# A change to a kernel

A Trainium2 kernel in raw Bass. Each change is traced through the code before it is run; then its result is given, and at the end why.

## The inputs

From the reference program:

~~~python
kernel_name = 'mk_seq_postln_d1_jaxref_r8_aa1f2b'
~~~

The reference program's inputs, by name, type and shape:

~~~text
L0_attn_x: float32 [1, 1024, 512]
L0_attn_Wq: float32 [512, 512]
L0_attn_Wkv: float32 [512, 256]
L0_attn_Wo: float32 [512, 512]
L0_attn_bo: float32 [512]
L0_ffn_gate_q: int32 [1792, 512]
L0_ffn_gate_absmax: float32 [14336]
L0_ffn_up_q: int32 [1792, 512]
L0_ffn_up_absmax: float32 [14336]
L0_ffn_down_q: int32 [512, 1792]
L0_ffn_down_absmax: float32 [14336]
~~~

## The kernel

This version passes the check below. Parts that the changes do not touch are left out, as marked.

~~~python
from contextlib import ExitStack
import numpy as np
import concourse.bass as bass
import concourse.mybir as mybir
F32, F32R, BF16, I32 = mybir.dt.float32, mybir.dt.float32r, mybir.dt.bfloat16, mybir.dt.int32
ALU, ACT, AX = mybir.AluOpType, mybir.ActivationFunctionType, mybir.AxisListType
P = 128
T, D, H, G = 1024, 512, 32, 8
HD = D // H
REP = H // G
KC = D // P
TT = T // P
HALF, NH = 512, T // 512
M = 1792
MT = M // P
BLOCK = 64
UNIT = 512
UNITS = 3 * MT
EPS = 1e-5
NEG = -3.0e38
SCALE = 1.0 / HD ** 0.5
Q_PART = (0, 0, 0, 1, 1, 2)
K_PART = (0, 1, 2, 0, 1, 0)
STACK = HD * len(Q_PART)
MROW = STACK
STACKM = STACK + 3
CODE = np.array([-1.0, -0.6961928009986877, -0.5250730514526367, -0.39491748809814453,
# ... lines 28 to 30 left out
ZERO_AT = 7
def hinges(side, starts):
    def fma(a, u, b):
        return np.float32(np.float64(a) * u + np.float64(b))
    def ulps(v, n):
        return (np.array([v], np.float32).view(np.int32) + np.int32(n)).view(np.float32)[0]
    want = {v: side * CODE[ZERO_AT + side * v] for v in range(1 + (8 if side > 0 else 7))}
    total, terms = {v: np.float32(0) for v in want}, []
    def search(v0):
        pts = [v for v in (v0, v0 + 1) if v in want]
        rest = [np.float64(want[v]) - np.float64(total[v]) for v in pts]
        slope = np.float32(rest[1] - rest[0] if len(pts) == 2 else 2 * rest[0])
        for da in sorted(range(-400, 401), key=abs):
            a = ulps(slope, da)
            for db in range(-3, 4):
                b = ulps(np.float32(rest[0] - np.float64(a) * v0), db) if v0 else np.float32(0)
                if (all(total[v] + max(fma(a, v, b), np.float32(0)) == want[v] for v in pts)
                        and all(fma(a, v, b) <= 0 for v in range(-8, v0))):
                    return a, b
        raise ValueError(v0)
    for v0 in starts:
        a, b = search(v0)
        terms.append((float(side * a), float(b)))
        for v in want:
            total[v] = total[v] + max(fma(a, v, b), np.float32(0))
    return terms
RIGHT, LEFT = hinges(1, (1, 3, 5, 7)), hinges(-1, (0, 2, 4, 6))
R0, R1, R2, R3, L1, L2, L3, L0 = range(8)
NLINE = 7
LINES = RIGHT + LEFT[1:]
SLOPE_L0 = LEFT[0][0]
LEAD = 12
MAX_TILES = [(i, kh, r) for i, kh in [(1, 0), (0, 0), (3, 0), (2, 0), (5, 1), (4, 1), (4, 0), (5, 0), (6, 0),
                                      (7, 0), (7, 1), (6, 1)] for r in range(REP)]
NMAX = len(MAX_TILES)
STEPS = [(qh, kt, pr) for qh in range(NH) for kt in range(4 * (qh + 1)) for pr in range(2)]
NST = len(STEPS)
NPV = NST // 2
TR_STEP = (NMAX - LEAD) // 2
EARLY_UNITS = 4
LOOP_UNITS = (2, 2, 1)
LATE = EARLY_UNITS + 2 * sum(LOOP_UNITS)
ATTN_UNITS = LATE + 6
NW = (UNITS - ATTN_UNITS) // 2
FREE = 1
def width(i, kh):
    return min(HALF, (i + 1) * P - kh * HALF)
def q_from(qh, kt):
    return max(qh * HALF, kt * P)
def build_program(nc, t):
    ctx = ExitStack()
    with ctx:
        base = (nc.sbuf_base + 63) // 64 * 64
        def at(name, kib, shape, dt):
            return nc.alloc_sbuf_tensor_at(name, shape, dt, offset=base + int(kib * 1024))
        xres = at("xres", 0, [P, TT, D], F32)
        ident_f = at("ident_f", 16, [P, P], F32)
# ... lines 88 to 109 left out
        E = 115
# ... lines 111 to 130 left out
        bo_all = at("bo_all", 204, [P, D], F32)
        gu_hi = at("gu_hi", E, [P, 2, 2 * UNIT], F32R)
        gu_lo = at("gu_lo", E + 8, [P, 2, 2 * UNIT], F32R)
        hid = at("hid", E + 16, [P, MT, T], F32)
        wd_hi = at("wd_hi", 46, [P, MT, D], F32R)
        WD_EARLY = 4
# ... lines 137 to 140 left out
        def wd_lo(j):
            return wd_lo_early[:, j, :] if j < WD_EARLY else wd_lo_rest[:, j - WD_EARLY, :]
        ps = nc.alloc_psum_tensor("ps", [P, 8, HALF], F32)
        B_MAX, B_CTX = (4, 5, 7), 6
        maxima_T = ps[0:32, B_MAX[2], 0:P]
        def sem(name):
            return ctx.enter_context(nc.semaphore(name))
        def sems(*names):
            return [sem(n) for n in names]
        xT_in = [sem(f"xT_in{k}") for k in range(KC)]
        w_in = [sem(f"w_in{k}") for k in range(KC)]
# ... lines 152 to 165 left out
        u_ready, line_ready, right_sum, left_pool, left_dve = sems("u_ready", "line_ready", "right_sum", "left_pool", "left_dve")
        dq_l0, dq_code, dq_w = sems("dq_l0", "dq_code", "dq_w")
        gu_hi_s, gu_lo_s = sems("gu_hi_s", "gu_lo_s")
        attn_out, ln_y, ln_st, ln_ag, ln_sd, ln_rs, ln_b, ln_x = sems(
            "attn_out", "ln_y", "ln_st", "ln_ag", "ln_sd", "ln_rs", "ln_b", "ln_x")
# ... lines 171 to 175 left out
        KQ = [("k", 0, 0), ("k", 0, 1)] + [("q", mt, hf) for mt in range(KC) for hf in range(NH)]
        NKQ = len(KQ)
        EARLY_FROM, EARLY_MAX = 7, 8
        def unit_slot(n):
            if isinstance(n, int) and n >= MT:
                return hid[:, (n - MT) // 2, (n - MT) % 2 * UNIT:((n - MT) % 2 + 1) * UNIT]
            return w_down[:, bass.ds(n, 1), :].rearrange("p a n -> p (a n)")
        def window_slot(j, which):
            return hid[:, bass.ds(j + (ATTN_UNITS - MT) // 2, 1), which * UNIT:(which + 1) * UNIT].rearrange(
                "p a n -> p (a n)")
        @block.sync
        def _(sp):
            def load_codes(n, buf=0, step=1):
                if step:
                    sp.wait_ge(u_ready, n - step + 1)
                sp.dma_start(codes[buf][:], t["codes"][bass.ds(n, 1), :, :].rearrange("a p n -> (a p) n")).then_inc(codes_in[buf], 16)
            def load_scales(n, buf=0, step=1):
                if step:
                    sp.wait_ge(dq_w, n - step + 1)
                sp.dma_start(scales[buf][:], t["scales"][bass.ds(n, 1), :, :].rearrange("a b n -> (a b) n").unsqueeze(1)
                             .to_broadcast([2, BLOCK, UNIT])).then_inc(scales_in[buf], 16)
            def load_queries(buf, g):
                for blk, part in enumerate(Q_PART):
                    sp.dma_start(q_stack[buf][HD * blk:HD * (blk + 1), :],
                                 t["q_scr"][part, bass.ds(g * REP * HD, REP * HD), :].rearrange(
                                     "(d r) t -> d (r t)", r=REP)).then_inc(stack_in[buf], 16)
            def load_keys(buf, g):
                for blk, part in enumerate(K_PART):
                    sp.dma_start(k_stack[buf][HD * blk:HD * (blk + 1), :],
                                 t["k_scr"][part, bass.ds(g * HD, HD), :]).then_inc(stack_in[buf], 16)
            def mrows(buf, g):
                sp.wait_ge(nm_all, g + 1)
                for c in range(3):
                    sp.dma_start(q_stack[buf][MROW + c:MROW + c + 1, :].rearrange("a (n q) -> a n q", q=P),
                                 neg_max[:, c, :]).then_inc(mrow_in, 16)
            def store_ctx(g, hf):
                sp.wait_ge(ctx_evac, NH * g + hf + 1 + FREE)
                sp.dma_start(t["ctx_scr"][bass.ds(g, 1), :, hf * HALF:(hf + 1) * HALF].rearrange("a p n -> (a p) n"),
                             ctx_raw[:, hf, :]).then_inc(ctx_stored[hf], 16)
            scr = t["ctx_scr"].rearrange("g (r two d) n -> (g r) two d n", two=2, d=HD)
# ... lines 216 to 237 left out
            for e, (which, mt, hf) in enumerate(KQ):
                sp.wait_ge(parts, e + 1)
                dst = t["k_scr"] if which == "k" else t["q_scr"]
                sp.dma_start(dst[:, mt * P:(mt + 1) * P, hf * HALF:(hf + 1) * HALF].rearrange("c p t -> p c t"),
                             qk_parts[:, e % 4, :, :]).then_inc(parts_stored[e % 4], 16)
# ... lines 243 to 267 left out
            sp.dma_start(bo_all[:], t["bo"].rearrange("(a n) -> a n", a=1).to_broadcast([P, D])).then_inc(bo_in, 16)
            def group(g, c, n, units):
                sp.wait_ge(st_ready, NST * g + 1)
                load_queries((c + 2) % 3, g + 2)
                load_keys((c + 2) % 3, g + 2)
                load_scales(n)
                load_codes(n + 1)
                store_ctx(g, 0)
                if units == 2:
                    load_scales(n + 1)
                    load_codes(n + 2)
                mrows((c + 1) % 3, g + 1)
                store_ctx(g, 1)
            with sp.Fori(0, 2) as it:
                for c in range(3):
                    group(it * 3 + c, c, it * sum(LOOP_UNITS) + EARLY_UNITS + sum(LOOP_UNITS[:c]), LOOP_UNITS[c])
            n = LATE
            load_ctx(0)
            load_scales(n)
# ... lines 287 to 313 left out
            with sp.Fori(0, TT) as tt:
                sp.wait_ge(ln_x, TT + tt + 1)
                sp.dma_start(t["out"][bass.ds(tt * P, P), :],
                             xres[:, bass.ds(tt, 1), :].rearrange("p a d -> p (a d)")).then_inc(out_s, 16)
            sp.wait_ge(out_s, 16 * TT)
        @block.gpsimd
        def _(pool):
# ... lines 321 to 330 left out
            N_CONSTS = 12
            def right_add(n, i, buf=0):
                pool.wait_ge(line_ready, n * NLINE + i + 2)
                if i:
                    pool.wait_ge(right_sum, n * 3 + i)
                pool.tensor_tensor(lines[buf][:, R0, :], lines[buf][:, R0, :], lines[buf][:, R1 + i, :],
                                   ALU.add).then_inc(right_sum, 1)
            def weight(n, out, buf, k):
                pool.wait_ge(dq_code, n + 1)
                pool.wait_ge(scales_in[buf], 16 * (k + 1))
                pool.tensor_tensor(out, lines[buf][:, L0, :], scales[buf][:], ALU.mult).then_inc(dq_w, 1)
            def unit(n, out):
                L = lines[0]
                for i in range(3):
                    right_add(n, i)
                pool.wait_ge(dq_l0, n + 1)
                for i, src in enumerate((L1, L2, L3)):
                    pool.wait_ge(line_ready, n * NLINE + i + 5)
                    if i:
                        pool.wait_ge(left_pool, n * 3 + i)
                    pool.tensor_tensor(L[:, L0, :], L[:, L0, :], L[:, src, :], ALU.add).then_inc(left_pool, 1)
                pool.wait_ge(right_sum, n * 3 + 3)
                pool.wait_ge(left_pool, n * 3 + 3)
                pool.tensor_tensor(L[:, L0, :], L[:, R0, :], L[:, L0, :], ALU.subtract).then_inc(dq_code, 1)
                weight(n, out, 0, n)
            def stage_v(buf, g):
                pool.tensor_copy(v_ones[buf][:, :, 0:HD], v_all[:, :, bass.ds(g * HD, HD)]).then_inc(v_staged, 1)
            for n in range(EARLY_UNITS - 1):
                unit(n, unit_slot(n))
# ... lines 360 to 362 left out
            unit(EARLY_UNITS - 1, unit_slot(EARLY_UNITS - 1))
            def group(g, c, n, count):
                pool.wait_ge(pv_done, NPV * g + 1)
                stage_v((c + 1) % 3, g + 1)
                for k in range(count):
                    unit(n + k, unit_slot(n + k))
            with pool.Fori(0, 2) as it:
                for c in range(3):
                    group(it * 3 + c, c, it * sum(LOOP_UNITS) + EARLY_UNITS + sum(LOOP_UNITS[:c]), LOOP_UNITS[c])
            group(6, 0, LATE, 2)
            for n in range(LATE + 2, ATTN_UNITS):
                if n == LATE + 4:
                    for hf in range(NH):
                        pool.wait_ge(ctx_stored[hf], 16 * (G + FREE))
# ... lines 377 to 388 left out
        def _(act):
            def line_pass(n, k, buf=0, prev=1):
                if k == 0:
                    act.wait_ge(u_ready, n + 1)
                    if prev:
                        act.wait_ge(dq_w, n + 1 - prev)
                a, b = LINES[k]
                act.activation(lines[buf][:, k, :], us[buf][:], ACT.Relu, bias=b, scale=a).then_inc(line_ready, 1)
            def unit(n, buf=0, prev=1):
                for k in range(NLINE):
                    line_pass(n, k, buf, prev)
            act.sem_inc(ctx_evac, FREE)
            for hf in range(NH):
                act.sem_inc(ctx_stored[hf], 16 * FREE)
            for kc in range(KC):
                act.wait_ge(xT_in[kc], 16)
                act.activation(xT_hi[:, kc, :], xT_raw[:, kc, :], ACT.Copy).then_inc(x_hi_s, 1)
                act.wait_ge(w_in[kc], 16)
                act.activation(w_hi[:, kc, :], w_raw[:, kc, :], ACT.Copy).then_inc(w_hi_s, 1)
            def high_part(e):
                act.wait_ge(proj, e + 1)
                if e >= 4:
                    act.wait_ge(parts_stored[e % 4], 16 * (e // 4))
                act.activation(qk_parts[:, e % 4, 0, :], ps[:, e % 4, :], ACT.Copy).then_inc(part_h, 1)
            def middle_part(e):
                act.wait_ge(part_r, e + 1)
                act.activation(qk_parts[:, e % 4, 1, :], resid[:, e % 2, :], ACT.Copy).then_inc(part_m, 1)
            for e in range(NKQ):
                high_part(e)
                if e not in (0, 4):
                    middle_part(e - 1)
                if e in (3, NKQ - 1):
                    middle_part(e)
                if e == 3:
                    for hf in range(NH):
                        act.wait_ge(v_proj, hf + 1)
                        act.activation(v_all[:, 4 * hf:4 * hf + 4, :], ps[:, 6 + hf, :], ACT.Copy).then_inc(v_ready, 1)
                    unit(0, prev=0)
                if e == 8:
                    unit(1)
            unit(2)
            act.wait_ge(wo_in, 16)
            act.activation(wo_hi[:], wo_raw[:], ACT.Copy).then_inc(wo_hi_s, 1)
            unit(3)
            def evac(g, hf):
                act.wait_ge(pv_done, NPV * g + (4 if hf == 0 else NPV))
                act.wait_ge(ctx_stored[hf], 16 * (g + FREE))
                act.activation(ctx_raw[:, hf, :], ps[:, B_CTX, :], ACT.Copy).then_inc(ctx_evac, 1)
            def split_ctx(ch):
                act.wait_ge(ctx_mul, ch + 1)
                act.activation(ctx_hi[:, ch, :], rsum_in[:], ACT.Copy).then_inc(ctx_hi_s, 1)
            def group(g, n, count, chunks=()):
                at_step = [5 + i for i in range(NLINE)] + [17 + i for i in range(NLINE)]
                for s, (qh, kt, pr) in enumerate(STEPS):
                    w = (qh + 1) * HALF - q_from(qh, kt)
                    act.wait_ge(st_ready, NST * g + s + 1)
                    if s >= 4:
                        act.wait_ge(pv_done, NPV * g + (s - 4) // 2 + 1)
                    act.activation(probs[:, s % 4, :, 0:w], ps[:, 2 * (s % 2):2 * (s % 2) + 2, 0:w], ACT.Exp,
                                   scale=SCALE).then_inc(exp_done, 1)
                    if s == 9:
                        evac(g, 0)
                    if s in at_step and at_step.index(s) < NLINE * count:
                        k = at_step.index(s)
                        line_pass(n + k // NLINE, k % NLINE)
                    for ch, step in chunks:
                        if s == step:
                            split_ctx(ch)
                evac(g, 1)
            with act.Fori(0, 2) as it:
                for c in range(3):
                    group(it * 3 + c, it * sum(LOOP_UNITS) + EARLY_UNITS + sum(LOOP_UNITS[:c]), LOOP_UNITS[c])
            group(6, LATE, 2, chunks=((0, 12),))
            group(7, LATE + 2, 2, chunks=((1, 4), (2, 16)))
            unit(LATE + 4)
            split_ctx(3)
            def std(n, slot):
                act.wait_ge(ln_ag, n + 1)
                act.activation(ln_std[:, slot, :], ln_mv[:, slot, 1:2], ACT.Sqrt, bias=eps[:]).then_inc(ln_sd, 1)
            def normalise(n, tt, slot):
                act.wait_ge(ln_b, n + 1)
                x_tt = xres[:, bass.ds(tt, 1), :].rearrange("p a d -> p (a d)")
                act.activation(x_tt, x_tt, ACT.Identity, bias=ln_nb[:, slot, :], scale=ln_rstd[:, slot, :]).then_inc(ln_x, 1)
            for tt in range(TT + 2):
                if tt < TT:
                    std(tt, tt % 4)
                if 1 <= tt <= TT:
                    normalise(tt - 1, tt - 1, (tt - 1) % 4)
                    if tt <= NLINE:
                        line_pass(LATE + 5, tt - 1)
                if tt >= 2:
                    act.wait_ge(x1T_ps, tt - 1)
                    act.activation(x1T_hi[:, :, (tt - 2) * P:(tt - 1) * P],
                                   ps[:, tt - 2, :].rearrange("p (c n) -> p c n", c=KC), ACT.Copy).then_inc(x1T_hi_s, 1)
            def silu(j, par):
                act.wait_ge(gate_up, 2 * j + 1)
                act.activation(hid[:, bass.ds(j, 1), :].rearrange("p a n -> p (a n)"),
                               ps[:, 4 * par:4 * par + 2, :].rearrange("p a n -> p (a n)"), ACT.Silu).then_inc(silu_s, 1)
            def window(j, par, first=False):
                n = 2 * j + ATTN_UNITS
                if first:
                    unit(n)
                act.wait_ge(gu_lo_s, j + 1)
                silu(j, par)
                if not first:
                    unit(n, 0, 2)
                unit(n + 1, 1, 0 if first else 2)
            window(0, 0, first=True)
            with act.Fori(1, NW - 3, 2) as j:
                window(j, 1)
                window(j + 1, 0)
            window(NW - 2, 1)
            window(NW - 1, 0)
            for j in range(NW, MT):
                act.wait_ge(gu_lo_s, j + 1)
                silu(j, j % 2)
                if j == NW:
                    act.wait_ge(dq_w, UNITS)
                half = MT // 2 * (j - NW)
                for i in range(half, min(half + MT // 2, MT)):
                    act.activation(wd_hi[:, i, :], w_down[:, i, :], ACT.Copy).then_inc(wd_hi_s, 1)
                if j == MT - 2:
                    act.wait_ge(hid_s, MT - 1)
                    act.activation(hid_hi[0][:, 0:MT - 1, :], hid[:, 0:MT - 1, 0:P], ACT.Copy).then_inc(hh_first, 1)
            def split_hidden(tt, par):
                act.activation(hid_hi[par][:], hid[:, :, bass.ds(tt * P, P)], ACT.Copy).then_inc(hh_s, 1)
            def out_tile(tt, par, more=True):
                if more:
                    act.wait_ge(down, tt + 1)
                    split_hidden(tt + 2, par)
                std(tt + TT, par)
                normalise(tt + TT, tt, par)
            act.wait_ge(hid_s, MT)
            act.activation(hid_hi[0][:, MT - 1, :], hid[:, MT - 1, 0:P], ACT.Copy).then_inc(hh_s, 1)
            split_hidden(1, 1)
            with act.Fori(0, TT - 3, 2) as tt:
                for par in range(2):
                    out_tile(tt + par, par)
            for par in range(2):
                out_tile(TT - 2 + par, par, more=False)
        @block.vector
        def _(dve):
            def u_of(n, buf, k, prev):
                dve.wait_ge(codes_in[buf], 16 * (k + 1))
                if prev:
                    dve.wait_ge(line_ready, (n + 1 - prev) * NLINE)
                    dve.wait_ge(dq_l0, n + 1 - prev)
                dve.tensor_scalar(us[buf][:], codes[buf][:], float(-ZERO_AT), None, ALU.add).then_inc(u_ready, 1)
            def first_left(n, buf, prev):
                dve.wait_ge(u_ready, n + 1)
                if prev:
                    dve.wait_ge(dq_w, n + 1 - prev)
                dve.tensor_scalar(lines[buf][:, L0, :], us[buf][:], SLOPE_L0, 0.0, ALU.mult, ALU.max).then_inc(dq_l0, 1)
            def make_u(n, prev=1):
                u_of(n, 0, n, prev)
                first_left(n, 0, prev)
            for b in range(3):
                dve.memset(k_stack[b][MROW:STACKM, :], 1.0).then_inc(k_ones, 1)
            for kc in range(KC):
                dve.wait_ge(x_hi_s, kc + 1)
                dve.tensor_tensor(xT_lo[:, kc, :], xT_raw[:, kc, :], xT_hi[:, kc, :].bitcast(F32), ALU.subtract).then_inc(x_lo_s, 1)
                dve.wait_ge(w_hi_s, kc + 1)
                dve.tensor_tensor(w_lo[:, kc, :], w_raw[:, kc, :], w_hi[:, kc, :].bitcast(F32), ALU.subtract).then_inc(w_lo_s, 1)
            make_u(0, prev=0)
            def residual(e):
                dve.wait_ge(part_h, e + 1)
                if e >= 2:
                    dve.wait_ge(parts, e - 1)
                dve.tensor_tensor(resid[:, e % 2, :], ps[:, e % 4, :], qk_parts[:, e % 4, 0, :], ALU.subtract).then_inc(part_r, 1)
            def low_part(e):
                dve.wait_ge(part_m, e + 1)
                dve.tensor_tensor(qk_parts[:, e % 4, 2, :], resid[:, e % 2, :], qk_parts[:, e % 4, 1, :],
                                  ALU.subtract).then_inc(parts, 1)
            def reduce(idx, k, buf):
                i, kh, r = MAX_TILES[k]
                n = width(i, kh)
                dve.wait_ge(max_scores, idx + 1)
                dst = row_max[:, buf, r * TT + i:r * TT + i + 1] if kh == 0 else row_max_hi[:, r, i - 4:i - 3]
                dve.reduce_max(dst, ps[:, B_MAX[k % 3], 0:n], AX.X).then_inc(max_done, 1)
            def combine(g, buf):
                dve.wait_ge(max_done, NMAX * g + NMAX)
                v = row_max[:, buf, :].rearrange("p (r i) -> p r i", r=REP)[:, :, 4:8]
                dve.tensor_tensor(v, v, row_max_hi[:], ALU.max).then_inc(max_all, 1)
            def negate(g, first=False):
                dve.wait_ge(max_T, g + 1)
                if not first:
                    dve.wait_ge(mrow_in, 48 * g)
                dve.tensor_scalar(neg_max[:, 0, :], maxima_T, -1.0, None, ALU.mult).then_inc(nm_h, 1)
                dve.wait_ge(nm_h, g + 1)
                dve.scalar_tensor_tensor(neg_max_f[:], maxima_T, -1.0, neg_max[:, 0, :], ALU.mult, ALU.subtract).then_inc(nm_r, 1)
                dve.wait_ge(nm_r, g + 1)
                dve.tensor_copy(neg_max[:, 1, :], neg_max_f[:]).then_inc(nm_m, 1)
                dve.wait_ge(nm_m, g + 1)
                dve.tensor_tensor(neg_max[:, 2, :], neg_max_f[:], neg_max[:, 1, :], ALU.subtract).then_inc(nm_all, 1)
            early = 0
            for e in range(NKQ):
                if e >= EARLY_FROM:
                    for _ in range(EARLY_MAX):
                        reduce(early, early, 0)
                        early += 1
                residual(e)
                if e not in (0, 4):
                    low_part(e - 1)
                if e in (3, NKQ - 1):
                    low_part(e)
                if e == 7:
                    make_u(1)
            for k in range(early, NMAX):
                reduce(k, k, 0)
                if k == early + 9:
                    make_u(2)
            combine(0, 0)
            negate(0, first=True)
            for k in range(LEAD):
                reduce(NMAX + k, k, 1)
            make_u(3)
            def invert_sums(ch):
                dve.wait_ge(sums_in, 16 * (ch + 1))
                dve.reciprocal(sums[:], sums[:]).then_inc(sums_inv, 1)
            def scale_ctx(ch):
                dve.wait_ge(ctx_loaded, 16 * (ch + 1))
                dve.wait_ge(rsum_loaded, 16 * (ch + 1))
                dve.tensor_tensor(rsum_in[:], ctx_in[:], rsum_in[:], ALU.mult).then_inc(ctx_mul, 1)
            def ctx_low(ch):
                dve.wait_ge(ctx_hi_s, ch + 1)
                dve.tensor_tensor(ctx_lo[:, ch, :], rsum_in[:], ctx_hi[:, ch, :].bitcast(F32), ALU.subtract).then_inc(ctx_lo_s, 1)
            def group(g, c, n, units, count=NMAX, before={}):
                for s in range(count):
                    k = (LEAD + s) % NMAX
                    if s in before:
                        before[s]()
                    if s == 9:
                        make_u(n)
                    if s == 31 and units == 2:
                        make_u(n + 1)
                    if s == 0:
                        dve.wait_ge(max_all, g + 1)
                    reduce(NMAX * (g + 1) + LEAD + s, k, (c + 1 + (LEAD + s) // NMAX) % 3)
                    if s == NMAX - LEAD - 1:
                        combine(g + 1, (c + 1) % 3)
                    if s == NMAX - LEAD + 1:
                        negate(g + 1)
                if count == NMAX - LEAD:
                    negate(g + 1)
            with dve.Fori(0, 2) as it:
                for c in range(3):
                    group(it * 3 + c, c, it * sum(LOOP_UNITS) + EARLY_UNITS + sum(LOOP_UNITS[:c]), LOOP_UNITS[c])
            group(6, 0, LATE, 2, count=NMAX - LEAD, before={
                8: lambda: invert_sums(0), 20: lambda: scale_ctx(0), 26: lambda: ctx_low(0)})
            invert_sums(1)
            make_u(LATE + 2)
            scale_ctx(1)
            dve.wait_ge(xres_in, 16)
            dve.wait_ge(bo_in, 16)
            dve.tensor_tensor(xres[:], xres[:], bo_all[:].unsqueeze(1).to_broadcast([P, TT, D]), ALU.add).then_inc(bo_added, 1)
            ctx_low(1)
            dve.wait_ge(wo_hi_s, 1)
            dve.tensor_tensor(wo_lo[:], wo_raw[:], wo_hi[:].bitcast(F32), ALU.subtract).then_inc(wo_lo_s, 1)
            invert_sums(2)
            scale_ctx(2)
            ctx_low(2)
            make_u(LATE + 3)
            def split_gate_up(j, par):
                slot = hid[:, bass.ds(j, 1), :].rearrange("p a n -> p (a n)")
                dve.wait_ge(dq_w, 2 * j + MT + 2)
                dve.tensor_copy(gu_hi[:, par, :], slot).then_inc(gu_hi_s, 1)
                dve.wait_ge(gu_hi_s, j + 1)
                dve.tensor_tensor(gu_lo[:, par, :], slot, gu_hi[:, par, :].bitcast(F32), ALU.subtract).then_inc(gu_lo_s, 1)
            dve.wait_ge(pv_done, NPV * G)
            split_gate_up(0, 0)
            invert_sums(3)
            split_gate_up(1, 1)
            make_u(LATE + 4)
            scale_ctx(3)
            ctx_low(3)
            def x_tile(tt):
                return xres[:, bass.ds(tt, 1), :].rearrange("p a d -> p (a d)")
            def ln_sum(n, tt, src):
                dve.tensor_tensor(x_tile(tt), src, x_tile(tt), ALU.add).then_inc(ln_y, 1)
            def ln_statistics(n, tt, slot):
                dve.wait_ge(ln_y, n + 1)
                dve.bn_stats(ln_stats[:, slot % 2, :], x_tile(tt)).then_inc(ln_st, 1)
            def ln_variance(n, slot):
                dve.wait_ge(ln_st, n + 1)
                dve.bn_aggr(ln_mv[:, slot, :], ln_stats[:, slot % 2, :]).then_inc(ln_ag, 1)
            def ln_inverse(n, slot):
                dve.wait_ge(ln_sd, n + 1)
                dve.reciprocal(ln_rstd[:, slot, :], ln_std[:, slot, :]).then_inc(ln_rs, 1)
            def ln_bias(n, slot):
                dve.wait_ge(ln_rs, n + 1)
                dve.scalar_tensor_tensor(ln_nb[:, slot, :], ln_mv[:, slot, 0:1], -1.0, ln_rstd[:, slot, :],
                                         ALU.mult, ALU.mult).then_inc(ln_b, 1)
            dve.wait_ge(bo_added, 1)
            for tt in range(TT + 3):
                if tt < TT:
                    dve.wait_ge(attn_out, tt + 1)
                    ln_sum(tt, tt, ps[:, tt, :])
                if 1 <= tt <= TT:
                    ln_inverse(tt - 1, (tt - 1) % 4)
                if tt < TT:
                    if tt >= 4:
                        dve.wait_ge(ln_x, tt - 3)
                    ln_statistics(tt, tt, tt % 4)
                if 1 <= tt <= TT:
                    ln_bias(tt - 1, (tt - 1) % 4)
                if tt < TT:
                    ln_variance(tt, tt % 4)
                if tt == 0:
                    make_u(LATE + 5)
                if tt >= 3:
                    dve.wait_ge(x1T_hi_s, tt - 2)
                    dve.tensor_tensor(x1T_lo[:, :, (tt - 3) * P:(tt - 2) * P],
                                      ps[:, tt - 3, :].rearrange("p (c n) -> p c n", c=KC),
                                      x1T_hi[:, :, (tt - 3) * P:(tt - 2) * P].bitcast(F32), ALU.subtract).then_inc(x1T_lo_s, 1)
            def hidden_product(j, par):
                dve.wait_ge(gate_up, 2 * j + 2)
                dve.wait_ge(silu_s, j + 1)
                slot = hid[:, bass.ds(j, 1), :].rearrange("p a n -> p (a n)")
                dve.tensor_tensor(slot, slot, ps[:, 4 * par + 2:4 * par + 4, :].rearrange("p a n -> p (a n)"),
                                  ALU.mult).then_inc(hid_s, 1)
            def left_sum(n, buf, i, done):
                dve.wait_ge(line_ready, n * NLINE + i + 5)
                if i:
                    dve.wait_ge(left_dve, done + i)
                else:
                    dve.wait_ge(dq_l0, n + 1)
                dve.tensor_tensor(lines[buf][:, L0, :], lines[buf][:, L0, :], lines[buf][:, L1 + i, :],
                                  ALU.add).then_inc(left_dve, 1)
            def code_of(n, buf, done):
                dve.wait_ge(left_dve, done + 3)
                dve.wait_ge(right_sum, n * 3 + 3)
                dve.tensor_tensor(lines[buf][:, L0, :], lines[buf][:, R0, :], lines[buf][:, L0, :],
                                  ALU.subtract).then_inc(dq_code, 1)
            def window(j, par, first=False, last=False):
                n = 2 * j + ATTN_UNITS
                if not first:
                    hidden_product(j, par)
                    split_gate_up(j + 2, par)
                for i in range(3):
                    left_sum(n, 0, i, 6 * j)
                code_of(n, 0, 6 * j)
                if first:
                    hidden_product(j, par)
                    split_gate_up(j + 2, par)
                if not last:
                    u_of(n + 2, 0, j + ATTN_UNITS + 1, 2)
                first_left(n + 1, 1, 0 if first else 2)
                for i in range(3):
                    left_sum(n + 1, 1, i, 6 * j + 3)
                code_of(n + 1, 1, 6 * j + 3)
                if not last:
                    first_left(n + 2, 0, 2)
                    u_of(n + 3, 1, j + 1, 2)
            u_of(ATTN_UNITS, 0, ATTN_UNITS, 1)
            first_left(ATTN_UNITS, 0, 1)
            u_of(ATTN_UNITS + 1, 1, 0, 0)
            window(0, 0, first=True)
            with dve.Fori(1, NW - 3, 2) as j:
                window(j, 1)
                window(j + 1, 0)
            window(NW - 2, 1)
            window(NW - 1, 0, last=True)
            def down_low(j):
                dve.wait_ge(wd_hi_s, j + 1)
                dve.tensor_tensor(wd_lo(j), w_down[:, j, :], wd_hi[:, j, :].bitcast(F32), ALU.subtract).then_inc(wd_lo_s, 1)
            def hidden_low(tt, par):
                dve.wait_ge(hh_s, tt + 1)
                dve.tensor_tensor(hid_lo[par][:], hid[:, :, bass.ds(tt * P, P)], hid_hi[par][:].bitcast(F32),
                                  ALU.subtract).then_inc(hl_s, 1)
            hidden_product(NW, NW % 2)
            split_gate_up(NW + 2, NW % 2)
            for j in range(WD_EARLY):
                down_low(j)
            hidden_product(NW + 1, (NW + 1) % 2)
            dve.wait_ge(hh_first, 1)
            dve.tensor_tensor(hid_lo[0][:, 0:MT - 1, :], hid[:, 0:MT - 1, 0:P],
                              hid_hi[0][:, 0:MT - 1, :].bitcast(F32), ALU.subtract).then_inc(hl_first, 1)
            hidden_product(NW + 2, (NW + 2) % 2)
            for j in range(WD_EARLY, WD_EARLY + 2):
                down_low(j)
            dve.wait_ge(hh_s, 1)
            dve.tensor_tensor(hid_lo[0][:, MT - 1, :], hid[:, MT - 1, 0:P],
                              hid_hi[0][:, MT - 1, :].bitcast(F32), ALU.subtract).then_inc(hl_s, 1)
            for j in range(WD_EARLY + 2, MT):
                down_low(j)
            hidden_low(1, 1)
            def out_tile(tt, par, more=True):
                dve.wait_ge(down, tt + 1)
                dve.wait_ge(ln_x, tt + TT - 1)
                ln_sum(tt + TT, tt, ps[:, par, :])
                ln_statistics(tt + TT, tt, par)
                ln_variance(tt + TT, par)
                if more:
                    hidden_low(tt + 2, par)
                ln_inverse(tt + TT, par)
                ln_bias(tt + TT, par)
            for tt in range(TT):
                out_tile(tt, tt % 2, more=tt < TT - 2)
        @block.tensor
        def _(pe):
            def three_pass(out, a_hi, a_lo, b_hi, b_lo, chunks, start=True, stop=True):
                mm, n, at_ = None, 3 * len(chunks), 0
                for c in chunks:
                    for a, b in ((a_hi, b_hi), (a_hi, b_lo), (a_lo, b_hi)):
                        mm = pe.matmul(out, a(c), b(c), start=start and at_ == 0, stop=stop and at_ == n - 1)
                        at_ += 1
                return mm
            def max_tile(idx, k, buf, free=True):
                i, kh, r = MAX_TILES[k]
                n = width(i, kh)
                bank = B_MAX[k % 3]
                diag = n < HALF or (i + 1) * P == (kh + 1) * HALF
                if free:
                    pe.wait_ge(max_done, idx - 2)
                mm = pe.matmul(ps[:, bank, 0:n], q_stack[buf][0:STACK, r * T + i * P:r * T + (i + 1) * P],
                               k_stack[buf][0:STACK, kh * HALF:kh * HALF + n], start=True, stop=not diag)
                if diag:
                    mm = pe.matmul(ps[:, bank, n - P:n], ident_b[:], mask_q[:], start=False, stop=True)
                mm.then_inc(max_scores, 1)
            def project(e, chunks):
                which, mt, hf = KQ[e]
                col = 4 * P if which == "k" else mt * P
                return three_pass(ps[:, e % 4, :], lambda c: w_hi[:, c, col:col + P], lambda c: w_lo[:, c, col:col + P],
                                  lambda c: xT_hi[:, c, hf * HALF:(hf + 1) * HALF],
                                  lambda c: xT_lo[:, c, hf * HALF:(hf + 1) * HALF], chunks,
                                  start=chunks[0] == 0, stop=chunks[-1] == KC - 1)
            for kc in range(KC):
                pe.wait_ge(x_lo_s, kc + 1)
# ... lines 817 to 829 left out
            for e in range(4, NKQ):
# ... lines 831 to 838 left out
                for half in range(2):
# ... lines 840 to 844 left out
                    for _ in range(EARLY_MAX // 2):
                        max_tile(early, early, 0, free=early >= 3)
                        early += 1
            def transpose_max(g, buf, first=False):
                pe.wait_ge(max_all, g + 1)
                if not first:
                    pe.wait_ge(nm_all, g)
                pe.transpose(maxima_T, row_max[:, buf, :], ident_f[:]).then_inc(max_T, 1)
            def score_step(g, s, buf, first=False):
                qh, kt, pr = STEPS[s]
                q0 = q_from(qh, kt)
                n = (qh + 1) * HALF - q0
                diag = q0 == kt * P
                if s >= 2 or not first:
                    pe.wait_ge(exp_done, NST * g + s - 1)
                for a in range(2):
                    r = 2 * pr + a
                    bank = 2 * (s % 2) + a
                    mm = pe.matmul(ps[:, bank, 0:n], k_stack[buf][0:STACKM, kt * P:(kt + 1) * P],
                                   q_stack[buf][0:STACKM, r * T + q0:r * T + q0 + n], start=True, stop=not diag)
                    if diag:
                        mm = pe.matmul(ps[:, bank, 0:P], ident_b[:], mask_k[:], start=False, stop=True)
# ... lines 867 to 885 left out
            for k in range(LEAD):
# ... lines 887 to 889 left out
                if k == 1:
                    transpose_max(0, 0, first=True)
            def first_steps(g, c, first=False):
                pe.wait_ge(mrow_in, 48 * (g + 1))
                for s in range(2):
                    score_step(g, s, c, first)
            def group(g, it, c, count=NMAX, last=False):
                pe.wait_ge(v_staged, g + 1)
                for s in range(NST):
                    if s >= 2:
                        score_step(g, s, c)
                    for k in (2 * s, 2 * s + 1):
                        if k >= count:
                            continue
                        if k == NMAX - LEAD:
                            pe.wait_ge(stack_in[(c + 2) % 3], 192 * (it + (c + 2) // 3 + 1))
                        if k == NMAX - LEAD + 2:
                            pe.wait_ge(nm_r, g + 2)
                        max_tile(NMAX * (g + 1) + LEAD + k, (LEAD + k) % NMAX, (c + 1 + (LEAD + k) // NMAX) % 3)
                    if s == TR_STEP and count:
                        transpose_max(g + 1, (c + 1) % 3)
                    if s >= 3 and s % 2 == 1:
                        pv(g, (s - 3) // 2, c)
                if not last:
                    first_steps(g + 1, (c + 1) % 3)
                pv(g, NPV - 1, c)
            first_steps(0, 0, first=True)
            with pe.Fori(0, 2) as it:
                for c in range(3):
                    group(it * 3 + c, it, c)
            group(6, 2, 0, count=NMAX - LEAD)
            group(7, 2, 1, count=0, last=True)
            def wo_tile(tt, chunks):
                return three_pass(ps[:, tt, :], lambda c: ctx_hi[:, c, tt * P:(tt + 1) * P],
                                  lambda c: ctx_lo[:, c, tt * P:(tt + 1) * P], lambda c: wo_hi[:, c, :],
                                  lambda c: wo_lo[:, c, :], chunks, start=chunks[0] == 0, stop=chunks[-1] == KC - 1)
            def x1_transpose(tt):
                pe.wait_ge(ln_x, tt + 1)
                for c in range(KC):
                    mm = pe.transpose(ps[:, tt, c * P:(c + 1) * P], xres[:, tt, c * P:(c + 1) * P], ident_f[:])
                mm.then_inc(x1T_ps, 1)
# ... lines 931 to 942 left out
            def gate_or_up(par, which, hf):
                return three_pass(ps[:, 4 * par + 2 * which + hf, :],
                                  lambda c: gu_hi[:, par, which * UNIT + c * P:which * UNIT + (c + 1) * P],
                                  lambda c: gu_lo[:, par, which * UNIT + c * P:which * UNIT + (c + 1) * P],
                                  lambda c: x1T_hi[:, c, hf * HALF:(hf + 1) * HALF],
                                  lambda c: x1T_lo[:, c, hf * HALF:(hf + 1) * HALF], range(KC))
            for tt in range(4):
                x1_transpose(tt)
            for j in range(2):
                pe.wait_ge(gu_lo_s, j + 1)
                for which in range(2):
                    x1_transpose(4 + 2 * j + which)
# ... lines 955 to 960 left out
            with pe.Fori(2, MT - 1, 2) as j:
                for par in range(2):
                    pe.wait_ge(hid_s, j + par - 1)
                    pe.wait_ge(gu_lo_s, j + par + 1)
                    for which in range(2):
                        for hf in range(NH):
                            mm = gate_or_up(par, which, hf)
                        mm.then_inc(gate_up, 1)
            def down_tile(tt, par, first=False):
                for j in range(MT):
                    if first:
                        pe.wait_ge(wd_lo_s, j + 1)
                    if j == (MT - 1 if first and par == 0 else 0):
                        pe.wait_ge(hl_s, tt + 1)
                    for p3 in range(3):
                        a = (hid_hi, hid_hi, hid_lo)[p3][par][:, j, :]
                        b = wd_lo(j) if p3 == 1 else wd_hi[:, j, :]
                        mm = pe.matmul(ps[:, par, :], a, b, start=j == 0 and p3 == 0, stop=j == MT - 1 and p3 == 2)
                mm.then_inc(down, 1)
            pe.wait_ge(hid_s, MT - 1)
            pe.wait_ge(hl_first, 1)
            for par in range(2):
                down_tile(par, par, first=True)
            with pe.Fori(2, TT - 1, 2) as tt:
                for par in range(2):
                    pe.wait_ge(ln_y, tt + par + TT - 1)
                    down_tile(tt + par, par)
def kernel(L0_attn_x, L0_attn_Wq, L0_attn_Wkv, L0_attn_Wo, L0_attn_bo, L0_ffn_gate_q, L0_ffn_gate_absmax,
# ... lines 989 to 994 left out
    def wide(q):
        return np.asarray(q).reshape(MT, P, KC, P).transpose(0, 3, 2, 1).reshape(MT, P, UNIT)
    def wide_scale(a):
        return np.asarray(a).reshape(MT, P, KC, 2).transpose(0, 3, 2, 1).reshape(MT, 2, UNIT)
    gate_up = np.stack([wide(L0_ffn_gate_q), wide(L0_ffn_up_q)], 1).reshape(2 * MT, P, UNIT)
    gate_up_s = np.stack([wide_scale(L0_ffn_gate_absmax), wide_scale(L0_ffn_up_absmax)], 1).reshape(2 * MT, 2, UNIT)
# ... lines 1001 to 1009 left out
    t = {k: nc.dram_tensor(k, list(v.shape), mybir.dt.from_np(v.dtype), kind="ExternalInput").ap()
         for k, v in arrays.items()}
    t["q_scr"] = nc.dram_tensor("q_scr", [3, D, T], BF16, kind="Internal").ap()
    t["k_scr"] = nc.dram_tensor("k_scr", [3, P, T], BF16, kind="Internal").ap()
    t["ctx_scr"] = nc.dram_tensor("ctx_scr", [G, P, T], F32, kind="Internal").ap()
    t["rsum_scr"] = nc.dram_tensor("rsum_scr", [KC, 2 * REP, T], F32, kind="Internal").ap()
    t["out"] = nc.dram_tensor("out", [T, D], F32, kind="ExternalOutput").ap()
    build_program(nc, t)
    r = run_bass_kernel_spmd(nc, [arrays], core_ids=[0])
    return np.asarray(r.results[0]["out"]).reshape(1, T, D)
~~~

## The check

Each version is built for the chip and then run in the instruction-level simulator with its race detector on. The run must end, and the outputs must be finite and agree with the reference within bounds. A version can fail by a data race, a semaphore race, a deadlock, NaN or inf, wrong values, a read of memory that it has not written, or a refusal by the build. The simulator fills memory that was never written with NaN and refuses most reads of bytes that still belong to an earlier tile.

## Change 1, to the kernel above

~~~diff
--- before.py
+++ after.py
@@ -459,7 +459,7 @@
                 for c in range(3):
                     group(it * 3 + c, it * sum(LOOP_UNITS) + EARLY_UNITS + sum(LOOP_UNITS[:c]), LOOP_UNITS[c])
             group(6, LATE, 2, chunks=((0, 12),))
-            group(7, LATE + 2, 2, chunks=((1, 4), (2, 16)))
+            group(7, LATE + 2, 2, chunks=((1, 8), (2, 20)))
             unit(LATE + 4)
             split_ctx(3)
             def std(n, slot):
~~~

### Trace

1. The diff has one hunk, in the ACT queue: the call for head group 7 changes `chunks=((1, 4), (2, 16))` to `chunks=((1, 8), (2, 20))`. `split_ctx(1)` moves from after step 4 to after step 8, and `split_ctx(2)` from after step 16 to after step 20. Touched: reads of `rsum_in`, writes of `ctx_hi[:, 1]` and `ctx_hi[:, 2]`, the wait on `ctx_mul`, and increments of `ctx_hi_s`. Shapes, banks and addresses stay.

2. Numbers. `STEPS` has 4·2 entries for qh=0 and 8·2 for qh=1, so NST = 24 and steps run 0..23; both 8 and 20 are reached, so each split is still emitted once. LATE = 4 + 2·5 = 14, so group 7 on ACT carries units 16 and 17. `at_step` is 5..11 and 17..23. With count=2 all fourteen entries pass `at_step.index(s) < NLINE * count`: unit 16 has its line passes at 5..11, unit 17 at 17..23.

3. The ACT order is now: step 5 `line_pass(16, 0)`, steps 6 and 7, step 8 `line_pass(16, 3)` followed by `split_ctx(1)`, step 9 `evac(7, 0)`, steps 10 and 11, step 17 `line_pass(17, 0)`, steps 18 and 19, step 20 `line_pass(17, 3)` followed by `split_ctx(2)`. ACT is a strict FIFO per the Trainium skill's tensor engine page, and a wait earlier in its stream holds everything behind it.

4. The DVE order after group 6 is: `invert_sums(1)`, `make_u(16)`, `scale_ctx(1)`, the `xres` add, `ctx_low(1)`, `wo_lo`, `invert_sums(2)`, `scale_ctx(2)`, `ctx_low(2)`, `make_u(17)`.

5. Does moving chunk 1 to step 8 starve anything? ACT at step 5 waits `u_ready >= 17`, given by `make_u(16)`. That call stands before `ctx_low(1)`, so it needs no `split_ctx(1)`. It needs `line_ready >= 16·7 = 112`, the passes of units 0..15, all issued before group 7, and `dq_w >= 16` for `first_left`. `split_ctx(1)` then waits `ctx_mul >= 2`, which `scale_ctx(1)` gives. `ctx_low(1)` waits `ctx_hi_s >= 2` and gets it after step 8. Up to there nothing behind `ctx_low(1)` on DVE is needed by ACT steps 5..8: those line passes of unit 16 after k=0 have no wait at all. Chunk 1 closes on `make_u(LATE + 2)` preceding `scale_ctx(1)`.

6. Does the same hold for chunk 2? At step 17, `line_pass(17, 0)` has k == 0 and executes `act.wait_ge(u_ready, n + 1)`, that is `u_ready >= 18`. Increments of `u_ready` come only from `u_of`, one a unit. Units 0..3, ten in the loop, 14 and 15 in group 6, and unit 16 make 17. The eighteenth is `make_u(LATE + 3)`.

7. `make_u(17)` stands behind `ctx_low(2)` on DVE, which executes `dve.wait_ge(ctx_hi_s, ch + 1)`, that is `ctx_hi_s >= 3`. Its printed source is `split_ctx`: chunk 0 in group 6 gives 1, chunk 1 gives 2, chunk 2 gives 3. The printed priming `sem_inc` calls name `ctx_evac` and `ctx_stored`, not `ctx_hi_s`. The third increment now lies after step 20 on ACT.

8. The cycle is therefore: ACT at step 17 waits for `u_ready` 18; DVE must first leave `ctx_low(2)`; that waits for `ctx_hi_s` 3; ACT issues it only after step 20, behind step 17. Before the change, step 16 came ahead of 17, so the third increment was already placed. No timing dissolves this, since both sides are in program order.

9. Could other engines break it? Pool's `unit(17, ...)` needs `line_ready` of unit 17 and only follows. PE goes on at most until `score_step` needs `exp_done` of step 17 or a later step, then stops as well. `exp_done` for step 17 itself is issued before the line pass, so the block is exactly at the `u_ready` wait.

10. Is a race met earlier? The delayed `split_ctx(1)` reads `rsum_in` longer; the next overwrite comes from `load_ctx(2)`, whose lines are left out. DVE's own `scale_ctx(2)` follows `ctx_low(1)`, which waits for `ctx_hi_s >= 2`, so that write is behind the read. `ctx_hi[:, ch, :]` slices are distinct, and neither split touches PSUM. No printed line offers a race.

11. Forecast: the ACT and DVE queues block on each other in group 7, with `u_ready` at 17 and `ctx_hi_s` at 2, on every schedule. Nothing certain precedes it, so the run is expected to stop as a deadlock.

Verdict before the run: it deadlocks (chance of passing: 2 in 100).

### Result

The version deadlocked.

~~~text
DeadlockException: Deadlock detected!
simulate(): machine quiescent with 42 timeline(s) still parked — deadlock:
  core 0 I-1165: parked on SemWait { wait: SyncWait { sync_type: semaphore, id: 163, ant_name: Some("line_ready"), wait_mode: sem_ge_imm, wait_value: Some(121), wait_reg: None }, receive_overhead_ns: 35 }
  core 0 I-2114: parked on SemWait { wait: SyncWait { sync_type: semaphore, id: 162, ant_name: Some("u_ready"), wait_mode: sem_ge_imm, wait_value: Some(18), wait_reg: None }, receive_overhead_ns: 4 }
  core 0 I-3512: parked on SemWait { wait: SyncWait { sync_type: semaphore, id: 156, ant_name: Some("ctx_hi_s"), wait_mode: sem_ge_imm, wait_value: Some(3), wait_reg: None }, receive_overhead_ns: 7 }
  core 0 I-555: parked on SemWait { wait: SyncWait { sync_type: semaphore, id: 162, ant_name: Some("u_ready"), wait_mode: sem_ge_imm, wait_value: Some(18), wait_reg: None }, receive_overhead_ns: 0 }
  core 0 I-6374: parked on SemWait { wait: SyncWait { sync_type: semaphore, id: 145, ant_name: Some("exp_done"), wait_mode: sem_ge_imm, wait_value: Some(187), wait_reg: None }, receive_overhead_ns: 29 }
[cut]
~~~

## Trying a fix

Step 8 names the fault: ACT I-2114 or I-555 is parked at `u_ready` 18, and the DVE at `ctx_hi_s` 3. `make_u(LATE + 3)` must precede `ctx_low(2)`, as chunk 1's already does, leaving both new ACT positions intact.

~~~diff
--- before.py
+++ after.py
@@ -647,6 +647,6 @@
             invert_sums(2)
             scale_ctx(2)
+            make_u(LATE + 3)
             ctx_low(2)
-            make_u(LATE + 3)
             def split_gate_up(j, par):
                 slot = hid[:, bass.ds(j, 1), :].rearrange("p a n -> p (a n)")
~~~

`make_u(17)` needs `line_ready` 119, complete after ACT step 11, and `dq_w` 17, so `u_ready` 18 no longer needs the third split; step 20 then frees `ctx_low(2)`. All counts stay. The risk is a left-out SP load of unit 17's codes behind a wait for `ctx_lo_s` 3, or one using `u_ready` in its place. Loading chunk 3 likely needs group 7's stored context, which makes the first unlikely. Chance of passing: 91 in 100.

The patched version passed the check.

The pass confirms that the left-out SP lines deliver unit 17's codes without the third `ctx_lo_s`; the forecast only guessed at those lines. It was not run on a chip. The patch cures the cycle, with both new ACT positions and all counts kept. `ctx_low(2)` now also stands behind the `line_ready` 119 and `dq_w` 17 waits of `make_u(LATE + 3)`. Placing that call before `scale_ctx(2)`, as chunk 1 does, is untested.

## Why change 1 failed

The rule comes from the code: two in-order queues block for good when the increment that each waits for stands, on the other, behind that other queue's wait. Before the change `split_ctx(2)` ran after step 16, one step ahead of `line_pass(17, 0)`, and that order alone protected these lines. A chip would hang as well, since the Trainium skill has an engine instruction wait until its semaphore is ready and calls the ScalarE and VectorE queues strict FIFO; not run there.

The trace in hindsight. The forecast was right, and steps 6 to 8 decided it. Step 9 is loose in "needs `exp_done` of step 17 or a later step": PE passes s = 19, which needs 186, and stops at s = 20 on 187, the increment of step 18. Step 5's point that chunk 1 closes at step 8 is borne out by the patched version, which keeps that position and passes. Step 10 leaves the overwrite by `load_ctx` to left-out lines; the patched version still has both late splits and ran to its end with no race reported.

To carry over. When a producing call is moved later in one engine's stream, list the waits it now follows, and check for each whether the increment it needs stands on another engine, directly or through further waits, behind a wait for the moved call's own increment.
